# A change to a kernel

A Trainium2 kernel in raw Bass. Each change is traced through the code before it is run; then its result is given, and at the end why.

## The inputs

From the reference program:

~~~python
kernel_name = 'mk_adj_resnorm_d2_adj_512_52d435'
~~~

The reference program's inputs, by name, type and shape:

~~~text
x: float32 [128, 128, 512]
adj: int32 [128, 128, 128]
L0_gnn_W1: float32 [512, 1024]
L0_gnn_att_src1: float32 [4, 256]
L0_gnn_att_dst1: float32 [4, 256]
L0_gnn_b1: float32 [1024]
L0_gnn_W2: float32 [1024, 512]
L0_gnn_att_src2: float32 [1, 512]
L0_gnn_att_dst2: float32 [1, 512]
L0_gnn_b2: float32 [512]
L1_gnn_W: float32 [512, 512]
L1_gnn_a: float32 [1024, 1]
~~~

## The kernel

This version passes the check below. Parts that the changes do not touch are left out, as marked.

~~~python
from contextlib import ExitStack
import concourse.bass as bass
from concourse import mybir
F32 = mybir.dt.float32
F32R = mybir.dt.float32r
BF16 = mybir.dt.bfloat16
I32 = mybir.dt.int32
ALU = mybir.AluOpType
ACT = mybir.ActivationFunctionType
AX = mybir.AxisListType
P = 128
MASKED = -9e15
SLOPE = 0.2
EPS = 1e-5
def resnorm_gat_kernel(nc, x, x_t, adj_t, w1, a_src1, a_dst1, b1, w2, a_src2, a_dst2, b2, w3, a3, out):
    B, N, D = x.shape
    H, F = a_src1.shape
    HF = H * F
    assert N == P and D % P == 0 and F == 256 and D == 512
    KT1, KT2, KT3 = D // P, HF // P, D // P
    C1 = HF + 2 * H
    C1P = C1 // 3
# ... lines 23 to 26 left out
    LOOP_FROM, LOOP_TO, STEPS = 6, B - 4, B + 4
    with ExitStack() as ctx:
        def sb(name, shape, dt=F32):
            return ctx.enter_context(nc.sbuf_tensor(name, shape, dt))
        def sem(name):
            return ctx.enter_context(nc.semaphore(name))
        ident = sb("ident", [P, P])
        ident_b = sb("ident_b", [P, P], BF16)
        not_eye = sb("not_eye", [P, P], BF16)
        w1_hi, w1_lo = sb("w1_hi", [P, KT1, C1], F32R), sb("w1_lo", [P, KT1, C1], F32R)
        w2_hi, w2_lo = sb("w2_hi", [P, KT2, C2], F32R), sb("w2_lo", [P, KT2, C2], F32R)
# ... lines 38 to 46 left out
        mask0, mask1 = sb("mask0", [P, 2, N], BF16), sb("mask1", [P, 2, N], BF16)
        mask_t = sb("mask_t", [P, N], BF16)
        att1, att2, att3 = sb("att1", [P, 2 * H]), sb("att2", [P, 2]), sb("att3", [P, 2])
        xl = sb("xl", [P, C1])
        xl_hi, xl_lo = sb("xl_hi", [P, HF], F32R), sb("xl_lo", [P, HF], F32R)
        z1, e1, p1 = sb("z1", [P, H, N]), sb("e1", [P, H, N]), sb("p1", [P, H, N])
        p1_hi, p1_lo = sb("p1_hi", [P, H, N], F32R), sb("p1_lo", [P, H, N], F32R)
        top1, ntop1, nmax1 = sb("top1", [P, H]), sb("ntop1", [P, H]), sb("nmax1", [P, H])
        den1, rden1 = sb("den1", [P, H]), sb("rden1", [P, H])
        p1_n = sb("p1_n", [P, H, N])
        neg, ex, h = sb("neg", [P, HF]), sb("ex", [P, HF]), sb("h", [P, HF])
        ht_hi, ht_lo = sb("ht_hi", [P, HF], F32R), sb("ht_lo", [P, HF], F32R)
        x2 = sb("x2", [P, C2])
        x2_hi, x2_lo = sb("x2_hi", [P, C2], F32R), sb("x2_lo", [P, C2], F32R)
        z2, e2, p2 = sb("z2", [P, N]), sb("e2", [P, N]), sb("p2", [P, N])
        p2_hi, p2_lo = sb("p2_hi", [P, N], F32R), sb("p2_lo", [P, N], F32R)
        top2, ntop2, nmax2 = sb("top2", [P, 1]), sb("ntop2", [P, 1]), sb("nmax2", [P, 1])
        den2, rden2 = sb("den2", [P, 1]), sb("rden2", [P, 1])
        y2, x1 = sb("y2", [P, D]), sb("x1", [P, 2, D])
        x1_hi, x1_lo = sb("x1_hi", [P, D], F32R), sb("x1_lo", [P, D], F32R)
        wh = sb("wh", [P, C2])
        wh_hi, wh_lo = sb("wh_hi", [P, C2], F32R), sb("wh_lo", [P, C2], F32R)
        z3, e3, p3 = sb("z3", [P, N]), sb("e3", [P, N]), sb("p3", [P, N])
        p3_hi, p3_lo = sb("p3_hi", [P, N], F32R), sb("p3_lo", [P, N], F32R)
        top3, ntop3, nmax3 = sb("top3", [P, 1]), sb("ntop3", [P, 1]), sb("nmax3", [P, 1])
        den3, rden3 = sb("den3", [P, 1]), sb("rden3", [P, 1])
        relu3, x1_relu3, y3 = sb("relu3", [P, D]), sb("x1_relu3", [P, D]), sb("y3", [P, D])
        res = sb("res", [P, 2, D])
        ln2, ln3 = sb("ln2", [P, 16]), sb("ln3", [P, 16])
        wide = ctx.enter_context(nc.psum_tensor("wide", [P, 3, 512], F32))
        pair = ctx.enter_context(nc.psum_tensor("pair", [P, 2, 512], F32))
        heads = ctx.enter_context(nc.psum_tensor("heads", [P, 2, 512], F32))
        score = ctx.enter_context(nc.psum_tensor("score", [P, 512], F32))
# ... lines 80 to 87 left out
        (xt_hi_s, xt_lo_s, x_b2_s, mask_t_s, mask0_s, mask1_s) = map(
            sem, ("xt_hi_s", "xt_lo_s", "x_b2_s", "mask_t_s", "mask0_s", "mask1_s"))
        (xw1_s, bcast1_s, pt1_s, av1_s, ht_s) = map(sem, ("xw1_s", "bcast1_s", "pt1_s", "av1_s", "ht_s"))
        (hw2_s, bcast2_s, pt2_s, av2_s, x1t_s) = map(sem, ("hw2_s", "bcast2_s", "pt2_s", "av2_s", "x1t_s"))
        (xw3_s, bcast3_s, av3_s) = map(sem, ("xw3_s", "bcast3_s", "av3_s"))
        (att1_s, xl_s, xl_hi_s, xl_lo_s) = map(sem, ("att1_s", "xl_s", "xl_hi_s", "xl_lo_s"))
        (top1_s, ntop1_s, nmax1_s, z1_s, e1_s, p1_s, rden1_s, p1_hi_s, p1_lo_s) = map(
            sem, ("top1_s", "ntop1_s", "nmax1_s", "z1_s", "e1_s", "p1_s", "rden1_s", "p1_hi_s", "p1_lo_s"))
        (p1_n_s, neg_s, ex_s, h_s, ht_hi_s, ht_lo_s) = map(sem, ("p1_n_s", "neg_s", "ex_s", "h_s", "ht_hi_s", "ht_lo_s"))
        x2_s, wh_s = sem("x2_s"), sem("wh_s")
        (att2_s, x2_hi_s, x2_lo_s, top2_s, ntop2_s, nmax2_s, z2_s, e2_s, p2_s, rden2_s, p2_hi_s, p2_lo_s) = map(
            sem, ("att2_s", "x2_hi_s", "x2_lo_s", "top2_s", "ntop2_s", "nmax2_s", "z2_s", "e2_s", "p2_s",
                  "rden2_s", "p2_hi_s", "p2_lo_s"))
        (y2_s, bn2_s, mv2_s, ve2_s, lnv2_s, guess2_s, step2_s, factor2_s, rstd2_s, x1_s, x1_hi_s, x1_lo_s) = map(
            sem, ("y2_s", "bn2_s", "mv2_s", "ve2_s", "lnv2_s", "guess2_s", "step2_s", "factor2_s", "rstd2_s",
                  "x1_s", "x1_hi_s", "x1_lo_s"))
        (att3_s, wh_hi_s, wh_lo_s, top3_s, ntop3_s, nmax3_s, z3_s, e3_s, p3_s, rden3_s, p3_hi_s, p3_lo_s) = map(
            sem, ("att3_s", "wh_hi_s", "wh_lo_s", "top3_s", "ntop3_s", "nmax3_s", "z3_s", "e3_s", "p3_s",
                  "rden3_s", "p3_hi_s", "p3_lo_s"))
        (relu3_s, x1_relu3_s, y3_s, bn3_s, mv3_s, ve3_s, lnv3_s, guess3_s, step3_s, factor3_s, rstd3_s, res_s) = map(
            sem, ("relu3_s", "x1_relu3_s", "y3_s", "bn3_s", "mv3_s", "ve3_s", "lnv3_s", "guess3_s", "step3_s",
                  "factor3_s", "rstd3_s", "res_s"))
        def live(g):
            return not isinstance(g, int) or 0 <= g < B
        def is_step(i, n):
            return isinstance(i, int) and i == n
        def wait(eng, s, g, per=1, short=0):
            if not isinstance(g, int) or g >= 0:
                eng.wait_ge(s, g * per + (per - short))
        def wait_dma(eng, s, g, c):
            if not isinstance(g, int) or g >= 0:
                eng.wait_ge(s[c], 8 * g + (16 - 8 * c))
# ... lines 120 to 137 left out
        for w, src, kts, per in ((W1, w1, KT1, 1), (W2, w2, KT2, 2), (W3, w3, KT3, 2)):
# ... lines 139 to 144 left out
        def products_through(u):
            return parts[u][6] + parts[u][2] * len(parts[u][0][5])
        def wait_weight(eng, us):
            eng.wait_ge(w_hi_made, us[-1] + 1)
            eng.wait_ge(w_lo_made, us[-1] + 1)
            eng.wait_ge(wa_hi_made, parts[us[0]][0][0])
            eng.wait_ge(wa_lo_made, parts[us[0]][0][0])
# ... lines 152 to 154 left out
            def rows(v, n):
                return v.unsqueeze(0).broadcast_to([P, n])
# ... lines 157 to 163 left out
            def load_xt(g, c):
                if live(g):
                    wait(sp, xt_hi_s, g - 2)
                    wait(sp, xt_lo_s, g - 2)
                    sp.dma_start(xt[:, c, :], x_t[g]).then_inc(xt_in[c], 16)
            def load_x(g, c):
                if live(g):
                    wait(sp, x_b2_s, g - 2)
                    sp.dma_start(x_in[:, c, :], x[g]).then_inc(x_in_s[c], 16)
            def load_adj(g, c):
                if live(g):
                    wait(sp, mask_t_s, g - 2)
                    wait(sp, mask1_s, g - 2)
                    sp.dma_start(adj[:, c, :], adj_t[g]).then_inc(adj_in[c], 16)
            def step(i, c):
                load_x(i, c)
                load_xt(i + 2, c)
                load_adj(i + 1, 1 - c)
                if is_step(i, 0):
                    load_part(PARTS3[1])
                g = i - 4
                if live(g):
                    wait(sp, res_s, g)
                    sp.dma_start(out[g], res[:, c, :]).then_inc(res_out[c], 16)
# ... lines 188 to 207 left out
        def _(pe):
# ... lines 209 to 217 left out
            def xw1(g, c, kts):
                if not live(g):
                    return
                if kts[0] == 0:
                    if isinstance(g, int) and g == 0:
                        wait_weight(pe, PARTS1)
                    wait(pe, xt_hi_s, g)
                    wait(pe, xt_lo_s, g)
                    wait(pe, wh_s, g - 3)
                    wait(pe, p2_lo_s, g - 2)
                for k in kts:
                    mm = split_matmul(
                        [wide[:, ch, 0:C1P] for ch in range(3)], k, KT1,
                        (xt_hi[:, c, k * P:(k + 1) * P], xt_lo[:, c, k * P:(k + 1) * P]),
                        (lambda ch: w1_hi[:, k, ch * C1P:(ch + 1) * C1P],
                         lambda ch: w1_lo[:, k, ch * C1P:(ch + 1) * C1P]))
                if kts[-1] == KT1 - 1:
                    mm.then_inc(xw1_s, 1)
            def hw2(g, kts):
                if not live(g):
                    return
                if kts[0] == 0:
                    if isinstance(g, int) and g == 0:
                        wait_weight(pe, PARTS2)
                    wait(pe, y2_s, g - 1)
                    wait(pe, z3_s, g - 2)
                    wait(pe, top3_s, g - 2)
                for k in kts:
                    if k in (0, KT2 // 2):
                        half = 1 if k == 0 else 0
                        wait(pe, ht_hi_s, g, 2, half)
                        wait(pe, ht_lo_s, g, 2, half)
                    mm = split_matmul(
                        [pair[:, ch, 0:C2P] for ch in range(2)], k, KT2,
                        (ht_hi[:, k * P:(k + 1) * P], ht_lo[:, k * P:(k + 1) * P]),
                        (lambda ch: w2_hi[:, k, ch * C2P:(ch + 1) * C2P],
                         lambda ch: w2_lo[:, k, ch * C2P:(ch + 1) * C2P]))
                if kts[-1] == KT2 - 1:
                    mm.then_inc(hw2_s, 1)
            def xw3(g, kts):
                if not live(g):
                    return
                if kts[0] == 0:
                    if isinstance(g, int) and g == 0:
                        wait_weight(pe, PARTS3)
                    wait(pe, x1_hi_s, g)
                    wait(pe, x1_lo_s, g)
                    if not isinstance(g, int) or g + 2 < B:
                        wait(pe, xl_s, g + 2)
                for k in kts:
                    mm = split_matmul(
                        [wide[:, ch, 0:C2P] for ch in range(2)], k, KT3,
                        (x1_hi[:, k * P:(k + 1) * P], x1_lo[:, k * P:(k + 1) * P]),
                        (lambda ch: w3_hi[:, k, ch * C2P:(ch + 1) * C2P],
                         lambda ch: w3_lo[:, k, ch * C2P:(ch + 1) * C2P]))
                if kts[-1] == KT3 - 1:
                    mm.then_inc(xw3_s, 1)
            def spread(dst, col, mask, n, done):
                for k in range(n):
                    pe.matmul(dst[:, k * N:(k + 1) * N], col[:, k:k + 1].broadcast_to([P, P]), ident[:, :],
                              is_transpose=True, start=(k == 0), stop=False, skip_group_check=True)
                pe.matmul(dst[:, 0:n * N].rearrange("p (k s) -> p k s", k=n), ident_b[:, :],
                          mask.unsqueeze(1).broadcast_to([P, n, N]), start=False, stop=True,
                          skip_group_check=True).then_inc(done, 1)
            def bcast1(g, c):
                if live(g):
                    wait(pe, att1_s, g)
                    wait(pe, mask0_s, g)
                    wait(pe, p1_lo_s, g - 1)
                    spread(score, att1, mask0[:, c, :], H, bcast1_s)
            def bcast2(g, c):
                if live(g):
                    wait(pe, att2_s, g)
                    wait(pe, x1_lo_s, g - 1)
                    spread(wide[:, 2, :], att2, mask0[:, c, :], 1, bcast2_s)
            def bcast3(g, c):
                if live(g):
                    wait(pe, att3_s, g)
                    wait(pe, mask1_s, g)
                    spread(pair[:, 1, :], att3, mask1[:, c, :], 1, bcast3_s)
            def pt1(g):
                if live(g):
                    wait(pe, p1_n_s, g)
                    for k in range(H):
                        mm = pe.transpose(score[:, k * N:(k + 1) * N], p1_n[:, k, :], ident[:, :])
                    mm.then_inc(pt1_s, 1)
            def pt2(g):
                if live(g):
                    wait(pe, p2_s, g)
                    pe.transpose(wide[:, 2, 0:N], p2[:, :], ident[:, :]).then_inc(pt2_s, 1)
            def av1(g):
                if live(g):
# ... lines 310 to 325 left out
            def ht(g):
                if live(g):
                    for half in range(2):
                        wait(pe, h_s, g, 2, 0)
                        for k in range(4):
                            f = half * 4 + k
                            mm = pe.transpose(heads[:, half, k * P:(k + 1) * P], h[:, f * P:(f + 1) * P],
                                              ident[:, :])
                        mm.then_inc(ht_s, 1)
            def av_wide(dst, p_hi, p_lo, v_hi, v_lo, done):
                for n, (a, b) in enumerate(((p_hi, v_hi), (p_hi, v_lo), (p_lo, v_hi))):
                    mm = pe.matmul(dst, a[:, :], b[:, 0:D], start=(n == 0), stop=(n == 2))
                mm.then_inc(done, 1)
# ... lines 339 to 345 left out
            def x1t(g, c):
                if live(g):
                    wait(pe, x1_s, g)
                    if not isinstance(g, int) or g + 2 < B:
                        wait(pe, xl_s, g + 2)
                    for k in range(KT3):
                        mm = pe.transpose(wide[:, 2, k * P:(k + 1) * P], x1[:, c, k * P:(k + 1) * P],
                                          ident[:, :])
                    mm.then_inc(x1t_s, 1)
            def av3(g):
                if live(g):
                    wait(pe, p3_hi_s, g)
                    wait(pe, p3_lo_s, g)
                    wait(pe, wh_hi_s, g)
                    wait(pe, wh_lo_s, g)
                    if not isinstance(g, int) or g + 2 < B:
                        wait(pe, ht_lo_s, g + 2, 2)
                    av_wide(heads[:, 0, :], p3_hi, p3_lo, wh_hi, wh_lo, av3_s)
            def step(i, c):
                xw1(i, c, [0])
                bcast3(i - 3, 1 - c)
                xw1(i, c, [1])
                ht(i - 1)
                xw1(i, c, [2, 3])
                hw2(i - 1, [0, 1])
                bcast1(i, c)
                av3(i - 3)
                hw2(i - 1, [2])
                x1t(i - 2, c)
                hw2(i - 1, [3, 4, 5, 6, 7])
                xw3(i - 2, [0])
                bcast2(i - 1, 1 - c)
                xw3(i - 2, [1])
                pt1(i)
                xw3(i - 2, [2, 3])
                pt2(i - 1)
                av1(i)
                av2(i - 1)
            run(pe, step)
        @block.scalar
        def _(act):
# ... lines 387 to 409 left out
            def exp3(g):
                if live(g):
                    wait(act, e3_s, g)
                    wait(act, nmax3_s, g)
                    wait(act, p3_lo_s, g - 1)
                    wait(act, rden3_s, g - 1)
                    act.activation(p3[:, :], e3[:, :], ACT.Exp, bias=nmax3[:, 0:1],
                                   accum_out=den3[:, 0:1]).then_inc(p3_s, 1)
                    wait(act, rden3_s, g)
                    wait(act, av3_s, g - 1)
                    act.activation(p3_hi[:, :], p3[:, :], ACT.Copy, scale=rden3[:, 0:1]).then_inc(p3_hi_s, 1)
            def x1_halves(g):
                if live(g):
                    wait(act, x1t_s, g)
                    wait(act, xw3_s, g - 1)
                    act.activation(x1_hi[:, :], wide[:, 2, :], ACT.Copy).then_inc(x1_hi_s, 1)
# ... lines 426 to 437 left out
            def root_guess(g, ln, ve_s, lnv_s, guess_s):
                if live(g):
                    wait(act, ve_s, g)
                    act.activation(ln[:, 9:10], ln[:, 8:9], ACT.Ln).then_inc(lnv_s, 1)
                    wait(act, lnv_s, g)
                    act.activation(ln[:, 10:11], ln[:, 9:10], ACT.Exp, scale=-0.5).then_inc(guess_s, 1)
            def relu_part3(g):
                if live(g):
                    wait(act, av3_s, g)
                    wait(act, x1_relu3_s, g - 1)
                    act.activation(relu3[:, :], heads[:, 0, :], ACT.Relu, scale=1.0 - SLOPE).then_inc(relu3_s, 1)
            def xl_halves(g):
                if live(g):
                    wait(act, xl_s, g)
                    wait(act, av1_s, g - 1, 2)
                    act.activation(xl_hi[:, :], xl[:, 0:HF], ACT.Copy).then_inc(xl_hi_s, 1)
            def project1(g):
                if live(g):
                    wait(act, top1_s, g)
                    wait(act, e1_s, g - 1)
                    for k in range(H):
                        last = act.activation(z1[:, k, :], score[:, k * N:(k + 1) * N], ACT.Identity,
                                              bias=att1[:, H + k:H + k + 1])
                    last.then_inc(z1_s, 1)
            def exp1(g):
                if live(g):
                    wait(act, e1_s, g)
                    wait(act, nmax1_s, g)
                    wait(act, p1_n_s, g - 1)
                    wait(act, rden1_s, g - 1)
                    for k in range(H):
                        act.activation(p1[:, k, :], e1[:, k, :], ACT.Exp, bias=nmax1[:, k:k + 1],
                                       accum_out=den1[:, k:k + 1]).then_inc(p1_s, 1)
            def p1_halves(g):
                if live(g):
                    wait(act, pt1_s, g)
                    wait(act, av1_s, g - 1, 2)
                    act.activation(p1_hi[:, :, :].rearrange("p a b -> p (a b)"), score[:, :],
                                   ACT.Copy).then_inc(p1_hi_s, 1)
            def x2_copy(g):
                if live(g):
                    wait(act, att2_s, g)
                    wait(act, x2_lo_s, g - 1)
                    wait(act, x2_hi_s, g - 1)
# ... lines 482 to 501 left out
            def elu_negative(g, b):
                if live(g):
# ... lines 504 to 508 left out
                    wait(act, h_s, g - 1, 2)
                    act.activation(ex[:, cols], neg[:, cols], ACT.Exp, scale=-1.0).then_inc(ex_s, 1)
            def step(i, c):
                wh_halves(i - 3)
                xt_halves(i + 1, 1 - c)
                ht_halves(i - 1)
                root_guess(i - 2, ln2, ve2_s, lnv2_s, guess2_s)
                exp3(i - 3)
                xl_halves(i)
                project1(i)
                x1_halves(i - 2)
                relu_part3(i - 3)
                exp1(i)
                if is_step(i, 0):
                    attention_hi(PARTS2)
                x2_copy(i - 1)
                x2_halves(i - 1)
                p1_halves(i)
                exp2(i - 1)
                p2_halves(i - 1)
                wh_copy(i - 2)
                root_guess(i - 3, ln3, ve3_s, lnv3_s, guess3_s)
                elu_negative(i, 0)
                elu_negative(i, 1)
                if is_step(i, 0):
                    weight_hi(PARTS3[1:])
                if is_step(i, 1):
                    attention_hi(PARTS3)
# ... lines 537 to 543 left out
        def _(dve):
            def attention_columns(us, vectors_in):
                dve.wait_ge(vectors_in, 16 if vectors_in is vectors3_in else 2 * 16)
                for u in us:
                    (_, _cols, _hi, _lo, wa, vectors), kt, n, _src, raw, _before, q = parts[u]
                    dve.wait_ge(raw_in[u], 16)
                    for t in range(n):
                        for j, (vec, at, length) in enumerate(vectors):
                            if q >= len(scratch):
                                dve.wait_ge(product_made, q - len(scratch) + 1)
                            dve.tensor_tensor_reduce(scratch[q % len(scratch)][:, 0:length],
                                                     raw[:, t, at:at + length], vec, 1.0, 0.0, ALU.mult,
                                                     ALU.add, wa[:, kt + t, j:j + 1]).then_inc(product_made, 1)
                            q += 1
            def top_of(g, dst, src, bc_s, top_s):
                if live(g):
                    wait(dve, bc_s, g)
                    dve.tensor_reduce(dst, src, AX.X, ALU.max).then_inc(top_s, 1)
            def negative_top(g, top, dst_col, ntop, top_s, ntop_s):
                if live(g):
                    wait(dve, top_s, g)
                    dve.scalar_tensor_tensor(out=ntop[:, :], in0=top[:, :], scalar=-1.0, in1=dst_col,
                                             op0=ALU.mult, op1=ALU.subtract).then_inc(ntop_s, 1)
            def negative_max(g, ntop, nmax, ntop_s, nmax_s, p_s, per):
                if live(g):
                    wait(dve, ntop_s, g)
                    wait(dve, p_s, g - 1, per)
                    dve.scalar_tensor_tensor(out=nmax[:, :], in0=ntop[:, :], scalar=SLOPE, in1=ntop[:, :],
                                             op0=ALU.mult, op1=ALU.min).then_inc(nmax_s, 1)
            def project(g, z, src, dst_col, e_s, z_s):
                if live(g):
                    wait(dve, e_s, g - 1)
                    dve.tensor_scalar(z[:, :], src, dst_col, None, ALU.add).then_inc(z_s, 1)
            def leaky(g, z, e, z_s, e_s, p_s, per):
                if live(g):
                    wait(dve, z_s, g)
                    wait(dve, p_s, g - 1, per)
                    dve.scalar_tensor_tensor(out=e, in0=z, scalar=SLOPE, in1=z,
                                             op0=ALU.mult, op1=ALU.max).then_inc(e_s, 1)
            def mask_of(dst, g, c, done):
                wait_dma(dve, adj_in, g, c)
                dve.tensor_scalar(dst, adj[:, c, :], 0.0, MASKED, ALU.is_le, ALU.mult).then_inc(done, 1)
            def make_mask1(g, c):
                if live(g):
                    wait(dve, bcast3_s, g - 2)
                    mask_of(mask1[:, c, :], g, c, mask1_s)
            def make_mask_t(g, c):
                if live(g):
                    wait(dve, mask0_s, g - 1)
                    mask_of(mask_t[:, :], g, c, mask_t_s)
            def att_wh(g):
                if live(g):
                    wait(dve, xw3_s, g)
                    dve.tensor_copy(att3[:, :], wide[:, 1, S2:S2 + 2]).then_inc(att3_s, 1)
            def elu(g, b):
                if live(g):
                    wait(dve, ex_s, g, 2, 1 - b)
                    wait(dve, ht_s, g - 1, 2)
                    cols = slice(b * 512, (b + 1) * 512)
                    dve.scalar_tensor_tensor(out=h[:, cols], in0=heads[:, b, :], scalar=0.0, in1=ex[:, cols],
                                             op0=ALU.max, op1=ALU.add).then_inc(h_s, 1)
            def residual2(g, c):
                if live(g):
                    wait(dve, av2_s, g)
                    wait(dve, x_b2_s, g)
                    dve.scalar_tensor_tensor(out=y2[:, :], in0=pair[:, 0, :], scalar=rden2[:, 0:1],
                                             in1=x_b2[:, c, :], op0=ALU.mult, op1=ALU.add).then_inc(y2_s, 1)
            def statistics(g, ln, y, y_s, bn_s):
                if live(g):
                    wait(dve, y_s, g)
                    dve.bn_stats(ln[:, 0:6], y[:, :]).then_inc(bn_s, 1)
            def mean_variance(g, ln, bn_s, mv_s):
                if live(g):
                    dve.wait_ge(bias_in, 2 * 16)
                    wait(dve, bn_s, g)
                    dve.bn_aggr(ln[:, 6:8], ln[:, 0:6]).then_inc(mv_s, 1)
            def add_eps(g, ln, mv_s, ve_s):
                if live(g):
                    wait(dve, mv_s, g)
                    dve.tensor_scalar(ln[:, 8:9], ln[:, 7:8], EPS, None, ALU.add).then_inc(ve_s, 1)
            def newton_step(g, ln, guess_s, step_s):
                if live(g):
                    wait(dve, guess_s, g)
                    dve.scalar_tensor_tensor(out=ln[:, 11:12], in0=ln[:, 10:11], scalar=ln[:, 10:11],
                                             in1=ln[:, 8:9], op0=ALU.mult, op1=ALU.mult).then_inc(step_s, 1)
            def newton_factor(g, ln, step_s, factor_s):
                if live(g):
                    wait(dve, step_s, g)
                    dve.tensor_scalar(ln[:, 12:13], ln[:, 11:12], -0.5, 1.5, ALU.mult,
                                      ALU.add).then_inc(factor_s, 1)
            def newton_root(g, ln, factor_s, rstd_s):
                if live(g):
                    wait(dve, factor_s, g)
                    dve.tensor_tensor(ln[:, 13:14], ln[:, 12:13], ln[:, 10:11], ALU.mult).then_inc(rstd_s, 1)
            def normalise2(g, c):
                if live(g):
                    wait(dve, rstd2_s, g)
                    wait(dve, x1_relu3_s, g - 2)
                    dve.tensor_scalar(x1[:, c, :], y2[:, :], ln2[:, 6:7], ln2[:, 13:14],
                                      ALU.subtract, ALU.mult).then_inc(x1_s, 1)
            def denominator(g, den, rden, p_s, per, used_s, rden_s):
                if live(g):
                    wait(dve, p_s, g, per)
                    wait(dve, used_s, g - 1)
                    dve.reciprocal(rden[:, :], den[:, :]).then_inc(rden_s, 1)
            def p3_rest(g):
                if live(g):
                    wait(dve, p3_hi_s, g)
                    wait(dve, av3_s, g - 1)
                    dve.scalar_tensor_tensor(out=p3_lo[:, :], in0=p3[:, :], scalar=rden3[:, 0:1], in1=p3_hi[:, :],
                                             op0=ALU.mult, op1=ALU.subtract).then_inc(p3_lo_s, 1)
            def x1_rest(g):
                if live(g):
                    wait(dve, x1_hi_s, g)
                    wait(dve, xw3_s, g - 1)
                    dve.tensor_tensor(x1_lo[:, :], wide[:, 2, :], x1_hi[:, :], ALU.subtract).then_inc(x1_lo_s, 1)
            def ht_rest(g, halves):
                if live(g):
                    for half in halves:
                        cols = slice(half * 512, (half + 1) * 512)
                        wait(dve, ht_hi_s, g, 2, 1 - half)
                        wait(dve, hw2_s, g - 1)
                        dve.scalar_tensor_tensor(out=ht_lo[:, cols], in0=heads[:, half, :], scalar=-1.0,
                                                 in1=ht_hi[:, cols], op0=ALU.add, op1=ALU.subtract).then_inc(ht_lo_s, 1)
            def residual3(g):
                if live(g):
                    wait(dve, x1_relu3_s, g)
                    dve.scalar_tensor_tensor(out=y3[:, :], in0=heads[:, 0, :], scalar=SLOPE, in1=x1_relu3[:, :],
                                             op0=ALU.mult, op1=ALU.add).then_inc(y3_s, 1)
            def normalise3(g, c):
                if live(g):
                    wait(dve, rstd3_s, g)
                    wait_dma(dve, res_out, g - 2, c)
                    dve.tensor_scalar(res[:, c, :], y3[:, :], ln3[:, 6:7], ln3[:, 13:14],
                                      ALU.subtract, ALU.mult).then_inc(res_s, 1)
            def att_xl(g):
                if live(g):
                    wait(dve, xw1_s, g)
                    wait(dve, bcast1_s, g - 1)
                    wait(dve, z1_s, g - 1)
                    dve.tensor_copy(att1[:, :], wide[:, 2, S1:S1 + 2 * H]).then_inc(att1_s, 1)
            def bias_xl(g):
                if live(g):
                    wait(dve, xl_hi_s, g - 1)
                    wait(dve, xl_lo_s, g - 1)
                    dve.tensor_tensor(xl[:, :].rearrange("p (a b) -> p a b", a=3), wide[:, :, 0:C1P],
                                      b1_rows[:, :].rearrange("p (a b) -> p a b", a=3),
                                      ALU.add).then_inc(xl_s, 1)
            def att_h(g):
                if live(g):
                    wait(dve, hw2_s, g)
                    dve.tensor_copy(att2[:, :], pair[:, 1, S2:S2 + 2]).then_inc(att2_s, 1)
            def p1_rest(g):
                if live(g):
                    wait(dve, p1_hi_s, g)
                    wait(dve, av1_s, g - 1, 2)
                    dve.tensor_tensor(p1_lo[:, :, :].rearrange("p a b -> p (a b)"), score[:, :],
                                      p1_hi[:, :, :].rearrange("p a b -> p (a b)"),
                                      ALU.subtract).then_inc(p1_lo_s, 1)
            def p2_rest(g):
                if live(g):
                    wait(dve, p2_hi_s, g)
                    wait(dve, av2_s, g - 1)
                    dve.tensor_tensor(p2_lo[:, :], wide[:, 2, 0:N], p2_hi[:, :], ALU.subtract).then_inc(p2_lo_s, 1)
            score_rows = score[:, :].rearrange("p (k s) -> p k s", k=H)
            def step(i, c):
                elu(i - 1, 0)
                newton_step(i - 4, ln3, guess3_s, step3_s)
                newton_factor(i - 4, ln3, step3_s, factor3_s)
                elu(i - 1, 1)
                newton_root(i - 4, ln3, factor3_s, rstd3_s)
                residual2(i - 2, c)
                normalise3(i - 4, c)
                statistics(i - 2, ln2, y2, y2_s, bn2_s)
                top_of(i - 3, top3[:, :], pair[:, 1, 0:N], bcast3_s, top3_s)
                make_mask1(i - 1, 1 - c)
                mean_variance(i - 2, ln2, bn2_s, mv2_s)
                negative_top(i - 3, top3, att3[:, 1:2], ntop3, top3_s, ntop3_s)
                ht_rest(i - 1, [0])
                add_eps(i - 2, ln2, mv2_s, ve2_s)
                project(i - 3, z3, pair[:, 1, 0:N], att3[:, 1:2], e3_s, z3_s)
                negative_max(i - 3, ntop3, nmax3, ntop3_s, nmax3_s, p3_s, 1)
                leaky(i - 3, z3[:, :], e3[:, :], z3_s, e3_s, p3_s, 1)
                ht_rest(i - 1, [1])
                if is_step(i, 1):
                    attention_columns(PARTS3[1:], vectors3_in)
                newton_step(i - 2, ln2, guess2_s, step2_s)
                att_xl(i)
                newton_factor(i - 2, ln2, step2_s, factor2_s)
                denominator(i - 3, den3, rden3, p3_s, 1, p3_lo_s, rden3_s)
                newton_root(i - 2, ln2, factor2_s, rstd2_s)
                p3_rest(i - 3)
                bias_xl(i)
                normalise2(i - 2, c)
                top_of(i, top1[:, :], score_rows, bcast1_s, top1_s)
                make_mask_t(i + 1, 1 - c)
                negative_top(i, top1, att1[:, H:2 * H], ntop1, top1_s, ntop1_s)
                negative_max(i, ntop1, nmax1, ntop1_s, nmax1_s, p1_s, H)
                leaky(i, z1[:, :, :], e1[:, :, :], z1_s, e1_s, p1_s, H)
                if is_step(i, 0):
                    attention_columns(PARTS2[3:], vectors2_in)
                x1_rest(i - 2)
                denominator(i, den1, rden1, p1_s, H, p1_n_s, rden1_s)
                att_h(i - 1)
                residual3(i - 3)
                top_of(i - 1, top2[:, :], wide[:, 2, 0:N], bcast2_s, top2_s)
                project(i - 1, z2, wide[:, 2, 0:N], att2[:, 1:2], e2_s, z2_s)
                negative_top(i - 1, top2, att2[:, 1:2], ntop2, top2_s, ntop2_s)
                leaky(i - 1, z2[:, :], e2[:, :], z2_s, e2_s, p2_s, 1)
                negative_max(i - 1, ntop2, nmax2, ntop2_s, nmax2_s, p2_s, 1)
                statistics(i - 3, ln3, y3, y3_s, bn3_s)
                p1_rest(i)
                mean_variance(i - 3, ln3, bn3_s, mv3_s)
                denominator(i - 1, den2, rden2, p2_s, 1, y2_s, rden2_s)
                add_eps(i - 3, ln3, mv3_s, ve3_s)
                att_wh(i - 2)
                p2_rest(i - 1)
                if is_step(i, 0):
                    attention_columns(PARTS3[:1], vectors3_in)
# ... lines 763 to 772 left out
        def _(pool):
            pool.memset(ident[:, :], 0.0).then_inc(ident_zero, 1)
            pool.wait_ge(ident_zero, 1)
            pool.affine_select(out=ident[:, :], in_=ident[:, :], compare_op=ALU.not_equal, fill=1.0, base=0,
                               pattern=[[-1, P]], channel_multiplier=1).then_inc(ident_made, 1)
            pool.wait_ge(ident_made, 1)
            pool.tensor_copy(ident_b[:, :], ident[:, :])
            pool.tensor_scalar(not_eye[:, :], ident[:, :], -1.0, 1.0, ALU.mult, ALU.add).then_inc(consts_made, 1)
            def weight_lo(us):
                for u in us:
                    (_, cols, hi, lo, *_), kt, n, _src, raw, _before, _done = parts[u]
                    pool.wait_ge(w_hi_made, u + 1)
                    pool.tensor_tensor(lo[:, kt:kt + n, 0:cols], raw, hi[:, kt:kt + n, 0:cols],
                                       ALU.subtract).then_inc(w_lo_made, 1)
            def attention_lo(us):
                number, cols, hi, lo, wa, _vectors = parts[us[0]][0]
                pool.wait_ge(wa_hi_made, number)
                pool.tensor_tensor(lo[:, :, cols:], wa[:, :, :], hi[:, :, cols:], ALU.subtract).then_inc(wa_lo_made, 1)
            def residual_bias(g, c):
                if live(g):
                    wait_dma(pool, x_in_s, g, c)
                    wait(pool, y2_s, g - 2)
                    pool.tensor_tensor(x_b2[:, c, :], x_in[:, c, :], b2_rows[:, :], ALU.add).then_inc(x_b2_s, 1)
            def residual_relu(g, c):
                if live(g):
                    wait(pool, relu3_s, g)
                    wait(pool, x1_s, g)
                    wait(pool, y3_s, g - 1)
                    pool.tensor_tensor(x1_relu3[:, :], x1[:, c, :], relu3[:, :], ALU.add).then_inc(x1_relu3_s, 1)
            def make_mask0(g, c):
                if live(g):
                    wait(pool, mask_t_s, g)
                    wait(pool, bcast2_s, g - 2)
                    pool.tensor_tensor(mask0[:, c, :], mask_t[:, :], not_eye[:, :], ALU.mult).then_inc(mask0_s, 1)
            def xl_rest(g):
                if live(g):
                    wait(pool, xl_hi_s, g)
                    wait(pool, av1_s, g - 1, 2)
                    pool.tensor_tensor(xl_lo[:, :], xl[:, 0:HF], xl_hi[:, :], ALU.subtract).then_inc(xl_lo_s, 1)
            def xt_rest(g, c):
                if live(g):
# ... lines 814 to 832 left out
            def step(i, c):
                wh_rest(i - 3)
                xt_rest(i + 1, 1 - c)
                residual_bias(i - 1, 1 - c)
                xl_rest(i)
                residual_relu(i - 3, 1 - c)
                normalise_p1(i)
                x2_rest(i - 1)
                make_mask0(i + 1, 1 - c)
                if is_step(i, 0):
                    attention_lo(PARTS2)
                    weight_lo(PARTS3)
                if is_step(i, 1):
                    attention_lo(PARTS3)
# ... lines 847 to 854 left out
def kernel(x, adj, L0_gnn_W1, L0_gnn_att_src1, L0_gnn_att_dst1, L0_gnn_b1, L0_gnn_W2, L0_gnn_att_src2,
# ... lines 856 to 860 left out
    B, N, D = x.shape
# ... lines 862 to 871 left out
    for name, a in given.items():
        a = np.ascontiguousarray(a)
        arrays[f"in_{name}"] = a
        args[name] = nc.dram_tensor(f"in_{name}", a.shape, mybir.dt.from_np(a.dtype), kind="ExternalInput").ap()
    args["out"] = nc.dram_tensor("out", (B, N, D), F32, kind="ExternalOutput").ap()
# ... lines 877 to 880 left out
~~~

## The check

Each version is built for the chip and then run in the instruction-level simulator with its race detector on. The run must end, and the outputs must be finite and agree with the reference within bounds. A version can fail by a data race, a semaphore race, a deadlock, NaN or inf, wrong values, a read of memory that it has not written, or a refusal by the build. The simulator fills memory that was never written with NaN and refuses most reads of bytes that still belong to an earlier tile. The race detector takes semaphore waits and drains, with what follows from them, as order. Queue order serves between TensorE's matmuls and transposes, except in the row-tile case below; on another engine it does not order a compute instruction's write after an earlier compute instruction's read, whatever the distance. It also counts as data races, when nothing orders them, two engines on one PSUM bank and 32-partition quadrant, reads included; two matmuls from different row tiles of one tiling mode into one bank and quadrant; and two Pool instructions in which different Q7 cores both read or both write the same 16 partitions, the cores being counted from each operand's start partition. A wait on an engine's compute instruction covers its earlier compute instructions. Most reads of SBUF or PSUM bytes last written under another tensor's name are refused, padding included.

## Change 1, to the kernel above

~~~diff
--- before.py
+++ after.py
@@ -31,7 +31,6 @@
         def sem(name):
             return ctx.enter_context(nc.semaphore(name))
         ident = sb("ident", [P, P])
-        ident_b = sb("ident_b", [P, P], BF16)
         not_eye = sb("not_eye", [P, P], BF16)
         w1_hi, w1_lo = sb("w1_hi", [P, KT1, C1], F32R), sb("w1_lo", [P, KT1, C1], F32R)
         w2_hi, w2_lo = sb("w2_hi", [P, KT2, C2], F32R), sb("w2_lo", [P, KT2, C2], F32R)
@@ -49,9 +48,9 @@
         att1, att2, att3 = sb("att1", [P, 2 * H]), sb("att2", [P, 2]), sb("att3", [P, 2])
         xl = sb("xl", [P, C1])
         xl_hi, xl_lo = sb("xl_hi", [P, HF], F32R), sb("xl_lo", [P, HF], F32R)
-        z1, e1, p1 = sb("z1", [P, H, N]), sb("e1", [P, H, N]), sb("p1", [P, H, N])
+        z1, e1, p1 = sb("z1", [P, H * N]), sb("e1", [P, H * N]), sb("p1", [P, H, N])
         p1_hi, p1_lo = sb("p1_hi", [P, H, N], F32R), sb("p1_lo", [P, H, N], F32R)
-        top1, ntop1, nmax1 = sb("top1", [P, H]), sb("ntop1", [P, H]), sb("nmax1", [P, H])
+        nmax1 = sb("nmax1", [P, H])
         den1, rden1 = sb("den1", [P, H]), sb("rden1", [P, H])
         p1_n = sb("p1_n", [P, H, N])
         neg, ex, h = sb("neg", [P, HF]), sb("ex", [P, HF]), sb("h", [P, HF])
@@ -60,7 +59,7 @@
         x2_hi, x2_lo = sb("x2_hi", [P, C2], F32R), sb("x2_lo", [P, C2], F32R)
         z2, e2, p2 = sb("z2", [P, N]), sb("e2", [P, N]), sb("p2", [P, N])
         p2_hi, p2_lo = sb("p2_hi", [P, N], F32R), sb("p2_lo", [P, N], F32R)
-        top2, ntop2, nmax2 = sb("top2", [P, 1]), sb("ntop2", [P, 1]), sb("nmax2", [P, 1])
+        nmax2 = sb("nmax2", [P, 1])
         den2, rden2 = sb("den2", [P, 1]), sb("rden2", [P, 1])
         y2, x1 = sb("y2", [P, D]), sb("x1", [P, 2, D])
         x1_hi, x1_lo = sb("x1_hi", [P, D], F32R), sb("x1_lo", [P, D], F32R)
@@ -68,7 +67,7 @@
         wh_hi, wh_lo = sb("wh_hi", [P, C2], F32R), sb("wh_lo", [P, C2], F32R)
         z3, e3, p3 = sb("z3", [P, N]), sb("e3", [P, N]), sb("p3", [P, N])
         p3_hi, p3_lo = sb("p3_hi", [P, N], F32R), sb("p3_lo", [P, N], F32R)
-        top3, ntop3, nmax3 = sb("top3", [P, 1]), sb("ntop3", [P, 1]), sb("nmax3", [P, 1])
+        nmax3 = sb("nmax3", [P, 1])
         den3, rden3 = sb("den3", [P, 1]), sb("rden3", [P, 1])
         relu3, x1_relu3, y3 = sb("relu3", [P, D]), sb("x1_relu3", [P, D]), sb("y3", [P, D])
         res = sb("res", [P, 2, D])
@@ -91,18 +90,18 @@
         (hw2_s, bcast2_s, pt2_s, av2_s, x1t_s) = map(sem, ("hw2_s", "bcast2_s", "pt2_s", "av2_s", "x1t_s"))
         (xw3_s, bcast3_s, av3_s) = map(sem, ("xw3_s", "bcast3_s", "av3_s"))
         (att1_s, xl_s, xl_hi_s, xl_lo_s) = map(sem, ("att1_s", "xl_s", "xl_hi_s", "xl_lo_s"))
-        (top1_s, ntop1_s, nmax1_s, z1_s, e1_s, p1_s, rden1_s, p1_hi_s, p1_lo_s) = map(
-            sem, ("top1_s", "ntop1_s", "nmax1_s", "z1_s", "e1_s", "p1_s", "rden1_s", "p1_hi_s", "p1_lo_s"))
+        (nmax1_s, z1_s, e1_s, p1_s, rden1_s, p1_hi_s, p1_lo_s) = map(
+            sem, ("nmax1_s", "z1_s", "e1_s", "p1_s", "rden1_s", "p1_hi_s", "p1_lo_s"))
         (p1_n_s, neg_s, ex_s, h_s, ht_hi_s, ht_lo_s) = map(sem, ("p1_n_s", "neg_s", "ex_s", "h_s", "ht_hi_s", "ht_lo_s"))
         x2_s, wh_s = sem("x2_s"), sem("wh_s")
-        (att2_s, x2_hi_s, x2_lo_s, top2_s, ntop2_s, nmax2_s, z2_s, e2_s, p2_s, rden2_s, p2_hi_s, p2_lo_s) = map(
-            sem, ("att2_s", "x2_hi_s", "x2_lo_s", "top2_s", "ntop2_s", "nmax2_s", "z2_s", "e2_s", "p2_s",
+        (att2_s, x2_hi_s, x2_lo_s, nmax2_s, z2_s, e2_s, p2_s, rden2_s, p2_hi_s, p2_lo_s) = map(
+            sem, ("att2_s", "x2_hi_s", "x2_lo_s", "nmax2_s", "z2_s", "e2_s", "p2_s",
                   "rden2_s", "p2_hi_s", "p2_lo_s"))
         (y2_s, bn2_s, mv2_s, ve2_s, lnv2_s, guess2_s, step2_s, factor2_s, rstd2_s, x1_s, x1_hi_s, x1_lo_s) = map(
             sem, ("y2_s", "bn2_s", "mv2_s", "ve2_s", "lnv2_s", "guess2_s", "step2_s", "factor2_s", "rstd2_s",
                   "x1_s", "x1_hi_s", "x1_lo_s"))
-        (att3_s, wh_hi_s, wh_lo_s, top3_s, ntop3_s, nmax3_s, z3_s, e3_s, p3_s, rden3_s, p3_hi_s, p3_lo_s) = map(
-            sem, ("att3_s", "wh_hi_s", "wh_lo_s", "top3_s", "ntop3_s", "nmax3_s", "z3_s", "e3_s", "p3_s",
+        (att3_s, wh_hi_s, wh_lo_s, nmax3_s, z3_s, e3_s, p3_s, rden3_s, p3_hi_s, p3_lo_s) = map(
+            sem, ("att3_s", "wh_hi_s", "wh_lo_s", "nmax3_s", "z3_s", "e3_s", "p3_s",
                   "rden3_s", "p3_hi_s", "p3_lo_s"))
         (relu3_s, x1_relu3_s, y3_s, bn3_s, mv3_s, ve3_s, lnv3_s, guess3_s, step3_s, factor3_s, rstd3_s, res_s) = map(
             sem, ("relu3_s", "x1_relu3_s", "y3_s", "bn3_s", "mv3_s", "ve3_s", "lnv3_s", "guess3_s", "step3_s",
@@ -241,7 +240,6 @@
                         wait_weight(pe, PARTS2)
                     wait(pe, y2_s, g - 1)
                     wait(pe, z3_s, g - 2)
-                    wait(pe, top3_s, g - 2)
                 for k in kts:
                     if k in (0, KT2 // 2):
                         half = 1 if k == 0 else 0
@@ -272,29 +270,25 @@
                          lambda ch: w3_lo[:, k, ch * C2P:(ch + 1) * C2P]))
                 if kts[-1] == KT3 - 1:
                     mm.then_inc(xw3_s, 1)
-            def spread(dst, col, mask, n, done):
+            def spread(dst, col, n, done):
                 for k in range(n):
-                    pe.matmul(dst[:, k * N:(k + 1) * N], col[:, k:k + 1].broadcast_to([P, P]), ident[:, :],
-                              is_transpose=True, start=(k == 0), stop=False, skip_group_check=True)
-                pe.matmul(dst[:, 0:n * N].rearrange("p (k s) -> p k s", k=n), ident_b[:, :],
-                          mask.unsqueeze(1).broadcast_to([P, n, N]), start=False, stop=True,
-                          skip_group_check=True).then_inc(done, 1)
-            def bcast1(g, c):
+                    mm = pe.matmul(dst[:, k * N:(k + 1) * N], col[:, k:k + 1].broadcast_to([P, P]), ident[:, :],
+                                   is_transpose=True, start=(k == 0), stop=(k == n - 1), skip_group_check=True)
+                mm.then_inc(done, 1)
+            def bcast1(g):
                 if live(g):
                     wait(pe, att1_s, g)
-                    wait(pe, mask0_s, g)
                     wait(pe, p1_lo_s, g - 1)
-                    spread(score, att1, mask0[:, c, :], H, bcast1_s)
-            def bcast2(g, c):
+                    spread(score, att1, H, bcast1_s)
+            def bcast2(g):
                 if live(g):
                     wait(pe, att2_s, g)
                     wait(pe, x1_lo_s, g - 1)
-                    spread(wide[:, 2, :], att2, mask0[:, c, :], 1, bcast2_s)
-            def bcast3(g, c):
+                    spread(wide[:, 2, :], att2, 1, bcast2_s)
+            def bcast3(g):
                 if live(g):
                     wait(pe, att3_s, g)
-                    wait(pe, mask1_s, g)
-                    spread(pair[:, 1, :], att3, mask1[:, c, :], 1, bcast3_s)
+                    spread(pair[:, 1, :], att3, 1, bcast3_s)
             def pt1(g):
                 if live(g):
                     wait(pe, p1_n_s, g)
@@ -363,18 +357,18 @@
                     av_wide(heads[:, 0, :], p3_hi, p3_lo, wh_hi, wh_lo, av3_s)
             def step(i, c):
                 xw1(i, c, [0])
-                bcast3(i - 3, 1 - c)
+                bcast3(i - 3)
                 xw1(i, c, [1])
                 ht(i - 1)
                 xw1(i, c, [2, 3])
                 hw2(i - 1, [0, 1])
-                bcast1(i, c)
+                bcast1(i)
                 av3(i - 3)
                 hw2(i - 1, [2])
                 x1t(i - 2, c)
                 hw2(i - 1, [3, 4, 5, 6, 7])
                 xw3(i - 2, [0])
-                bcast2(i - 1, 1 - c)
+                bcast2(i - 1)
                 xw3(i - 2, [1])
                 pt1(i)
                 xw3(i - 2, [2, 3])
@@ -451,14 +445,6 @@
                     wait(act, xl_s, g)
                     wait(act, av1_s, g - 1, 2)
                     act.activation(xl_hi[:, :], xl[:, 0:HF], ACT.Copy).then_inc(xl_hi_s, 1)
-            def project1(g):
-                if live(g):
-                    wait(act, top1_s, g)
-                    wait(act, e1_s, g - 1)
-                    for k in range(H):
-                        last = act.activation(z1[:, k, :], score[:, k * N:(k + 1) * N], ACT.Identity,
-                                              bias=att1[:, H + k:H + k + 1])
-                    last.then_inc(z1_s, 1)
             def exp1(g):
                 if live(g):
                     wait(act, e1_s, g)
@@ -466,7 +452,7 @@
                     wait(act, p1_n_s, g - 1)
                     wait(act, rden1_s, g - 1)
                     for k in range(H):
-                        act.activation(p1[:, k, :], e1[:, k, :], ACT.Exp, bias=nmax1[:, k:k + 1],
+                        act.activation(p1[:, k, :], e1[:, k * N:(k + 1) * N], ACT.Exp, bias=nmax1[:, k:k + 1],
                                        accum_out=den1[:, k:k + 1]).then_inc(p1_s, 1)
             def p1_halves(g):
                 if live(g):
@@ -515,7 +501,6 @@
                 root_guess(i - 2, ln2, ve2_s, lnv2_s, guess2_s)
                 exp3(i - 3)
                 xl_halves(i)
-                project1(i)
                 x1_halves(i - 2)
                 relu_part3(i - 3)
                 exp1(i)
@@ -555,25 +540,21 @@
                                                      raw[:, t, at:at + length], vec, 1.0, 0.0, ALU.mult,
                                                      ALU.add, wa[:, kt + t, j:j + 1]).then_inc(product_made, 1)
                             q += 1
-            def top_of(g, dst, src, bc_s, top_s):
+            def masked_scores(g, z, src, att, mask, mask_s, bc_s, e_s, z_s, heads_of=1):
                 if live(g):
                     wait(dve, bc_s, g)
-                    dve.tensor_reduce(dst, src, AX.X, ALU.max).then_inc(top_s, 1)
-            def negative_top(g, top, dst_col, ntop, top_s, ntop_s):
-                if live(g):
-                    wait(dve, top_s, g)
-                    dve.scalar_tensor_tensor(out=ntop[:, :], in0=top[:, :], scalar=-1.0, in1=dst_col,
-                                             op0=ALU.mult, op1=ALU.subtract).then_inc(ntop_s, 1)
-            def negative_max(g, ntop, nmax, ntop_s, nmax_s, p_s, per):
-                if live(g):
-                    wait(dve, ntop_s, g)
+                    wait(dve, mask_s, g)
+                    wait(dve, e_s, g - 1)
+                    for k in range(heads_of):
+                        last = dve.scalar_tensor_tensor(
+                            out=z[:, k * N:(k + 1) * N], in0=src[:, k * N:(k + 1) * N],
+                            scalar=att[:, heads_of + k:heads_of + k + 1], in1=mask, op0=ALU.add, op1=ALU.add)
+                    last.then_inc(z_s, 1)
+            def negative_max(g, e, nmax, e_s, nmax_s, p_s, per):
+                if live(g):
+                    wait(dve, e_s, g)
                     wait(dve, p_s, g - 1, per)
-                    dve.scalar_tensor_tensor(out=nmax[:, :], in0=ntop[:, :], scalar=SLOPE, in1=ntop[:, :],
-                                             op0=ALU.mult, op1=ALU.min).then_inc(nmax_s, 1)
-            def project(g, z, src, dst_col, e_s, z_s):
-                if live(g):
-                    wait(dve, e_s, g - 1)
-                    dve.tensor_scalar(z[:, :], src, dst_col, None, ALU.add).then_inc(z_s, 1)
+                    dve.tensor_reduce(nmax, e, AX.X, ALU.max, negate=True).then_inc(nmax_s, 1)
             def leaky(g, z, e, z_s, e_s, p_s, per):
                 if live(g):
                     wait(dve, z_s, g)
@@ -585,7 +566,7 @@
                 dve.tensor_scalar(dst, adj[:, c, :], 0.0, MASKED, ALU.is_le, ALU.mult).then_inc(done, 1)
             def make_mask1(g, c):
                 if live(g):
-                    wait(dve, bcast3_s, g - 2)
+                    wait(dve, z3_s, g - 2)
                     mask_of(mask1[:, c, :], g, c, mask1_s)
             def make_mask_t(g, c):
                 if live(g):
@@ -705,7 +686,6 @@
                     wait(dve, p2_hi_s, g)
                     wait(dve, av2_s, g - 1)
                     dve.tensor_tensor(p2_lo[:, :], wide[:, 2, 0:N], p2_hi[:, :], ALU.subtract).then_inc(p2_lo_s, 1)
-            score_rows = score[:, :].rearrange("p (k s) -> p k s", k=H)
             def step(i, c):
                 elu(i - 1, 0)
                 newton_step(i - 4, ln3, guess3_s, step3_s)
@@ -715,42 +695,37 @@
                 residual2(i - 2, c)
                 normalise3(i - 4, c)
                 statistics(i - 2, ln2, y2, y2_s, bn2_s)
-                top_of(i - 3, top3[:, :], pair[:, 1, 0:N], bcast3_s, top3_s)
                 make_mask1(i - 1, 1 - c)
                 mean_variance(i - 2, ln2, bn2_s, mv2_s)
-                negative_top(i - 3, top3, att3[:, 1:2], ntop3, top3_s, ntop3_s)
                 ht_rest(i - 1, [0])
                 add_eps(i - 2, ln2, mv2_s, ve2_s)
-                project(i - 3, z3, pair[:, 1, 0:N], att3[:, 1:2], e3_s, z3_s)
-                negative_max(i - 3, ntop3, nmax3, ntop3_s, nmax3_s, p3_s, 1)
+                masked_scores(i - 3, z3, pair[:, 1, 0:N], att3, mask1[:, 1 - c, :], mask1_s, bcast3_s, e3_s, z3_s)
+                newton_step(i - 2, ln2, guess2_s, step2_s)
                 leaky(i - 3, z3[:, :], e3[:, :], z3_s, e3_s, p3_s, 1)
+                newton_factor(i - 2, ln2, step2_s, factor2_s)
+                negative_max(i - 3, e3[:, :], nmax3[:, :], e3_s, nmax3_s, p3_s, 1)
                 ht_rest(i - 1, [1])
                 if is_step(i, 1):
                     attention_columns(PARTS3[1:], vectors3_in)
-                newton_step(i - 2, ln2, guess2_s, step2_s)
                 att_xl(i)
-                newton_factor(i - 2, ln2, step2_s, factor2_s)
                 denominator(i - 3, den3, rden3, p3_s, 1, p3_lo_s, rden3_s)
                 newton_root(i - 2, ln2, factor2_s, rstd2_s)
                 p3_rest(i - 3)
                 bias_xl(i)
                 normalise2(i - 2, c)
-                top_of(i, top1[:, :], score_rows, bcast1_s, top1_s)
+                masked_scores(i, z1, score, att1, mask0[:, c, :], mask0_s, bcast1_s, e1_s, z1_s, H)
                 make_mask_t(i + 1, 1 - c)
-                negative_top(i, top1, att1[:, H:2 * H], ntop1, top1_s, ntop1_s)
-                negative_max(i, ntop1, nmax1, ntop1_s, nmax1_s, p1_s, H)
-                leaky(i, z1[:, :, :], e1[:, :, :], z1_s, e1_s, p1_s, H)
+                leaky(i, z1[:, :], e1[:, :], z1_s, e1_s, p1_s, H)
+                negative_max(i, e1[:, :].rearrange("p (k s) -> p k s", k=H), nmax1[:, :], e1_s, nmax1_s, p1_s, H)
                 if is_step(i, 0):
                     attention_columns(PARTS2[3:], vectors2_in)
                 x1_rest(i - 2)
                 denominator(i, den1, rden1, p1_s, H, p1_n_s, rden1_s)
                 att_h(i - 1)
                 residual3(i - 3)
-                top_of(i - 1, top2[:, :], wide[:, 2, 0:N], bcast2_s, top2_s)
-                project(i - 1, z2, wide[:, 2, 0:N], att2[:, 1:2], e2_s, z2_s)
-                negative_top(i - 1, top2, att2[:, 1:2], ntop2, top2_s, ntop2_s)
+                masked_scores(i - 1, z2, wide[:, 2, 0:N], att2, mask0[:, 1 - c, :], mask0_s, bcast2_s, e2_s, z2_s)
                 leaky(i - 1, z2[:, :], e2[:, :], z2_s, e2_s, p2_s, 1)
-                negative_max(i - 1, ntop2, nmax2, ntop2_s, nmax2_s, p2_s, 1)
+                negative_max(i - 1, e2[:, :], nmax2[:, :], e2_s, nmax2_s, p2_s, 1)
                 statistics(i - 3, ln3, y3, y3_s, bn3_s)
                 p1_rest(i)
                 mean_variance(i - 3, ln3, bn3_s, mv3_s)
@@ -776,7 +751,6 @@
             pool.affine_select(out=ident[:, :], in_=ident[:, :], compare_op=ALU.not_equal, fill=1.0, base=0,
                                pattern=[[-1, P]], channel_multiplier=1).then_inc(ident_made, 1)
             pool.wait_ge(ident_made, 1)
-            pool.tensor_copy(ident_b[:, :], ident[:, :])
             pool.tensor_scalar(not_eye[:, :], ident[:, :], -1.0, 1.0, ALU.mult, ALU.add).then_inc(consts_made, 1)
             def weight_lo(us):
                 for u in us:
@@ -802,7 +776,7 @@
             def make_mask0(g, c):
                 if live(g):
                     wait(pool, mask_t_s, g)
-                    wait(pool, bcast2_s, g - 2)
+                    wait(pool, z2_s, g - 2)
                     pool.tensor_tensor(mask0[:, c, :], mask_t[:, :], not_eye[:, :], ALU.mult).then_inc(mask0_s, 1)
             def xl_rest(g):
                 if live(g):
~~~

### Trace

1. The hunks in order.
- `ident_b` disappears.
- z1 and e1 become flat [P, H * N]; the top and ntop tensors go.
- The semaphores top1..3_s and ntop1..3_s go.
- `hw2` loses its wait on top3_s.
- `spread` loses the mask matmul; the last transpose now carries stop and the increment.
- bcast1 and bcast3 lose their waits on mask0_s and mask1_s; bcast2 loses its mask argument only.
- ACT loses `project1`, and `exp1` indexes e1 flat.
- DVE gains `masked_scores` (PSUM score + att column + mask into z). `negative_max` becomes a negated max reduction over e.
- `make_mask1` now waits on z3_s at g - 2, where it waited on bcast3_s.
- The DVE step is reordered, with newton_step and newton_factor of layer 2 moved up.
- Pool loses the ident_b copy; `make_mask0` waits on z2_s at g - 2, where it waited on bcast2_s.

2. ident_b and the tops. Does a printed line still name them? `spread` now uses `ident` only, and the old readers of top and ntop (negative_top, the old negative_max, project1) are all deleted. Pool's `not_eye` reads `ident` behind `pool.wait_ge(ident_made, 1)`. Closed for the printed lines.

3. Shapes and operands. z1 is [P, H * N], written by `z[:, k * N:(k + 1) * N]` for k = 0..H-1, so all H slices are written before leaky reads them. In `masked_scores`, in0 is PSUM, in1 is an SBUF bf16 mask, and the scalar is an SBUF column `att[:, heads_of + k:heads_of + k + 1]`. For layers 2 and 3 that is column 1, the old `att2[:, 1:2]`. The Trainium skill's PSUM page allows VectorE at most one PSUM tensor input, and there is one here. The reduction over `e1` viewed as "p (k s)" gives H columns, matching nmax1.

4. Values. z is src + dst + mask, e is max(0.2z, z), and nmax is -max(e), so Exp sees at most 0. A masked entry gives about -1.8e15 and underflows to 0 unless the whole row is masked, where the entries round together and the exponent stays bounded. Nothing non-finite comes from this arithmetic.

5. The score bank. bcast1(g) writes `score`; masked_scores(g) waits on bcast1_s and reads it. pt1(g) overwrites it only after p1_n_s, which is downstream of rden1, p1, e1 and z1. So the removal of project1 leaves no reader behind. att1 is read by masked_scores, and `att_xl` waits on z1_s at g - 1 before rewriting it. Closed by that wait.

6. Pair bank 1 and the removed top3_s wait in hw2. Its DVE reader of bcast3's result is now masked_scores alone, counted by z3_s; `wait(pe, z3_s, g - 2)` remains in hw2 and covers the read. At step i, hw2(i - 1) waits for z3 of group i - 3, the group that bcast3 wrote earlier in that PE step. Closed.

7. mask0. make_mask0(i + 1) on Pool at step i writes the slot of group i - 1 after `wait(pool, z2_s, g - 2)`, that is z2 of group i - 1. That is incremented late in DVE step i by masked_scores(i - 1). Can Pool and DVE block each other? DVE needs mask0(i + 1) only at masked_scores(i + 1) in step i + 1, after z2 of i - 1 has been issued. The layer 1 reader of that slot ran earlier on DVE and is covered by the later z2 increment. Closed.

8. mask1, with the same question where writer and reader share one queue. The writer is `make_mask1(i - 1, 1 - c)`; inside it, g = i - 1 and the line is `wait(dve, z3_s, g - 2)`, so it asks for z3 of group i - 3. The helper turns this into `eng.wait_ge(s, g * per + (per - short))`, hence z3_s >= i - 2. The only printed increment of z3_s is `last.then_inc(z_s, 1)` in masked_scores(i - 3, z3, ...).

9. The order of these in the new DVE step: residual2, normalise3, statistics, `make_mask1(i - 1, 1 - c)`, mean_variance, ht_rest(i - 1, [0]), add_eps, then `masked_scores(i - 3, z3, ...)`. The wait therefore stands ahead of the instruction that meets it, on the same engine.

10. By hand. Step 0: g = -1, not live. Step 1: make_mask1(0) has index -2, so the helper issues no wait. Step 2: make_mask1(1) has index -1, no wait. Step 3: make_mask1(2) has index 0, so DVE waits for z3_s >= 1. masked_scores(0) for layer 3 first appears in step 3, four calls later; in steps 0 to 2 its group is -3, -2, -1 and `live` drops it. z3_s is 0 when DVE reaches the wait.

11. Could another engine raise z3_s? It is passed nowhere else as a semaphore to increment; PE's hw2 only waits on it. A single DVE queue cannot pass its wait to reach masked_scores(0), as VectorE's queue is strict FIFO in the Trainium skill's PSUM page. The same form recurs at a middle trip: at step 7, make_mask1(6) wants z3_s >= 5 while step 6 has raised it only to 4. The old wait was on bcast3_s, which PE raises in bcast3(i - 3) without needing this DVE instruction. The order was possible then and is not now.

12. Does the body of `run` matter? It is left out, but it calls `step`, and step indices below LOOP_FROM = 6 include 3. B is above 2, since LOOP_TO = B - 4 follows a start at 6. live(2) holds.

13. The remaining places. newton_step(i - 2) moved ahead of leaky; it waits on guess2_s, which follows add_eps of the same group issued before it on DVE, with ACT's root_guess ahead of exp3 in its step. No second printed cycle appears there. bcast3 without mask1_s still waits on att3_s, raised late in DVE step i - 1 after att_h(i - 2) has read pair bank 1. No race shows there.

14. Weighing. The accesses before step 3 show no race, and operands and values hold up. The wait in make_mask1 at step 3 is met on every schedule: DVE stops for good, then PE, ACT, Pool and the DMA queue stall on DVE's semaphores. The forecast is a deadlock.

Verdict before the run: it deadlocks (chance of passing: 3 in 100).

### Result

The version deadlocked.

~~~text
DeadlockException: Deadlock detected!
simulate(): machine quiescent with 7 timeline(s) still parked — deadlock:
  Core 0: DVE waits for an instruction of its own.
  The program has branches, so an instruction said to be still to come may never run.
  Core 0: DVE is stuck at I-3816 (EventSemaphore, just before kernel.py:566): z3_s (Sem195) is 0 and must be >= 1. DVE I-3828 (TensorScalarPtr, kernel.py:549) would add 1, but comes 8 instructions after this wait, on the same engine; 11 more instructions would add to it.
  Core 0: ACT is stuck at I-2685 (Activation, kernel.py:435): ve2_s (Sem182) is 1 and must be >= 2. DVE I-3825 (TensorScalarPtr, kernel.py:604) would add 1, but comes 6 instructions after I-3816, where DVE is stuck; 10 more instructions would add to it.
  Core 0: PL is stuck at I-5220 (EventSemaphore, just before kernel.py:785): xl_hi_s (Sem152) is 3 and must be >= 4. ACT I-2695 (Activation, kernel.py:447) would add 1, but comes 6 instructions after I-2685, where ACT is stuck; 8 more instructions would add to it.
  Core 0: SP is stuck at I-117 (DMACopy, kernel.py:176): mask1_s (Sem136) is 2 and must be >= 3. DVE I-3817 (TensorScalarPtr, kernel.py:566) would add 1, but comes 1 instruction after I-3816, where DVE is stuck; 9 more instructions would add to it.
  Core 0: PE is stuck at I-698 (EventSemaphore, just before kernel.py:213): z3_s (Sem195) is 0 and must be >= 1. DVE I-3828 (TensorScalarPtr, kernel.py:549) would add 1, but comes 8 instructions after I-3816, where DVE is stuck; 11 more instructions would add to it.
~~~

## Trying a fix

Steps 8 to 11 found it. DVE parks at I-3816 with z3_s (Sem195) at 0, wanting 1; I-3828, `masked_scores(0)` for layer 3, stands eight instructions behind. `make_mask1(i - 1, 1 - c)` must follow that reader and keep its wait, since both use one mask1 slot.

~~~diff
--- before.py
+++ after.py
@@ -696,9 +696,9 @@
                 normalise3(i - 4, c)
                 statistics(i - 2, ln2, y2, y2_s, bn2_s)
-                make_mask1(i - 1, 1 - c)
                 mean_variance(i - 2, ln2, bn2_s, mv2_s)
                 ht_rest(i - 1, [0])
                 add_eps(i - 2, ln2, mv2_s, ve2_s)
                 masked_scores(i - 3, z3, pair[:, 1, 0:N], att3, mask1[:, 1 - c, :], mask1_s, bcast3_s, e3_s, z3_s)
+                make_mask1(i - 1, 1 - c)
                 newton_step(i - 2, ln2, guess2_s, step2_s)
                 leaky(i - 3, z3[:, :], e3[:, :], z3_s, e3_s, p3_s, 1)
~~~

At step 3 `masked_scores(0)` can now raise z3_s to 1 before `make_mask1(2)` waits for it, and the wait keeps the overwrite behind the read. The mask for group i - 3 was made at step i - 2. SP's `load_adj(i + 1)` receives mask1_s later, but still before `make_mask_t(i + 1)` needs the data. The remaining risk is an ordering hole in the removed waits, hidden so far by the deadlock; the printed bank and buffer reuses appear covered. Chance of passing: 88 in 100.

The patched version passed the check.

The run confirms that the new order gets past the deadlock and that no ordering hole shows behind it; the patched version was not run on a chip. The patch cures the fault and keeps every part of the change. No other printed place needs mending.

## Why change 1 failed

The rule is that a wait stops its engine's later instructions, so an increment that stands behind the wait in the same queue can never meet it. Before the change the guard was bcast3_s, which PE raises in `bcast3(i - 3)` without needing anything that stands behind the wait on DVE.

A chip (not run) would hang too, as the skill's page on hangs names unsatisfiable semaphore waits.

The trace in hindsight. The forecast of a deadlock was right. Steps 8 to 10 decided it, and they hold.

Step 7 is false in "DVE needs mask0(i + 1) only at masked_scores(i + 1) in step i + 1". `make_mask_t(i + 2)` in step i + 1 also waits on it, through `wait(dve, mask0_s, g - 1)`, and layer 2 reads it in step i + 2. Both come after z2 of i - 1, so its conclusion stands. Step 2 is false in counting `project1` among the readers of top and ntop: it only waited on top1_s, and its deletion is still right. Step 14 is false for Pool, which the message shows parked on xl_hi_s, a semaphore that ACT raises and not DVE.

Step 12 rested on the left-out `run` and inferred its bound on B from LOOP_FROM and LOOP_TO; the message settles that step 3 is reached. Step 5 leaned on the left-out `normalise_p1`. The patched version's pass bears out step 13 on the moved newton calls.

To carry over. When a wait is moved to a semaphore that only the waiting engine raises, as when a buffer's reader moves to the engine that rewrites the buffer, check in the engine's issue order that the increments that the wait counts stand before it.
